# A change to a kernel

A Trainium2 kernel in Tile for eight cores. Each change is traced through the code before it is run; then its result is given, and at the end why.

## The inputs

From the reference program:

~~~python
kernel_name = 'mk_adaln_d1_jaxref_r4_b2df3d'
~~~

The reference program's inputs, by name, type and shape, before any split over the cores:

~~~text
L0_attn_x: bfloat16 [2, 2048, 256]
L0_attn_Wq: bfloat16 [256, 256]
L0_attn_bq: bfloat16 [256]
L0_attn_Aq: bfloat16 [8, 256]
L0_attn_Bq: bfloat16 [256, 8]
L0_attn_Wk: bfloat16 [256, 256]
L0_attn_bk: bfloat16 [256]
L0_attn_Ak: bfloat16 [8, 256]
L0_attn_Bk: bfloat16 [256, 8]
L0_attn_Wv: bfloat16 [256, 256]
L0_attn_bv: bfloat16 [256]
L0_attn_Av: bfloat16 [8, 256]
L0_attn_Bv: bfloat16 [256, 8]
L0_attn_Wo: bfloat16 [256, 256]
L0_attn_bo: bfloat16 [256]
L0_attn_Ao: bfloat16 [8, 256]
L0_attn_Bo: bfloat16 [256, 8]
L0_ffn_gate_w: bfloat16 [8, 256]
L0_ffn_shared_gate: bfloat16 [512, 256]
L0_ffn_shared_up: bfloat16 [512, 256]
L0_ffn_shared_down: bfloat16 [256, 512]
L0_ffn_r_gate: bfloat16 [8, 512, 256]
L0_ffn_r_up: bfloat16 [8, 512, 256]
L0_ffn_r_down: bfloat16 [8, 256, 512]
L0_c: bfloat16 [2, 256]
L0_wmod: bfloat16 [256, 1536]
~~~

## The kernel

This version passes the check below.

~~~python
import numpy as np
import concourse.bass as bass
import concourse.tile as tile
from concourse import mybir
dt = mybir.dt
AF = mybir.ActivationFunctionType
OP = mybir.AluOpType
F32, F16, BF, I32 = dt.float32, dt.float16, dt.bfloat16, dt.int32
KAPPA = 3.6
EPS = 1e-5
SQRT_MAGIC = 532487669.0
NQ = 128
FLOOR = 0
NBS = (3, 2)
def input_shard_spec():
    return {"L0_attn_x": ("core_a", None, None), "L0_c": ("core_a", None)}
def _constants():
    c = np.zeros((128, 4 * 128 + 2), np.float32)
    c[:, 0:128] = np.eye(128)
    for r in range(4):
        a = 32 * r
        c[a : a + 16, 128 + a + 16] = 1.0
        c[a : a + 16, 256 + a : 256 + a + 16] = KAPPA * KAPPA
        c[a + 16, 384 + a : 384 + a + 32] = 1.0
        c[a + 16, 512] = 1.0
        c[a + 16, 513] = -1.0
    return c.astype(mybir.dt.np(BF))
def kernel(tc: tile.TileContext, ins: dict, outs: list) -> None:
    nc = tc.nc
    P = "L0_attn_"
    x_d = ins[P + "x"]
    out_d = outs[0]
    PS = bass.MemoryType.PSUM
    ET = mybir.EngineType
    with (
        nc.allow_low_precision(reason="16-bit operands of matmuls"),
        tc.manual_schedule(),
        tc.tile_pool(name="sb", bufs=1) as sb,
        tc.tile_pool(name="pp", bufs=5) as pp,
        tc.tile_pool(name="psS", bufs=1, space=PS) as psS,
        tc.tile_pool(name="psA", bufs=1, space=PS) as psA,
        tc.tile_pool(name="psM", bufs=1, space=PS) as psM,
    ):
        wk_cm = tc.tile_pool(name="wk", bufs=2)
        wk = wk_cm.__enter__()
        pro_cm = tc.tile_pool(name="pro", bufs=1)
        pro = pro_cm.__enter__()
        cols = [0]
        cost = [0.0]
        def mm(o, lhsT, rhs, **kw):
            n = 1
            for d in rhs.shape[1:]:
                n *= d
            cols[0] += n
            cost[0] += n / 1.95
            nc.tensor.matmul(o, lhsT, rhs, skip_group_check=True, **kw)
        heat = sb.tile([128, 128], BF, name="heat")
        nc.vector.memset(heat[:], 0.0)
        both = [True]
        turn_no = [0]
        def bank(shape, dtype, name, tag=None):
            if tag is None:
                turn_no[0] += 1
                tag = "mh"[turn_no[0] % 2] if both[0] else "m"
            esz = 2 if dtype in (F16, BF) else 4
            return psM.tile(shape, dtype, name=name, tag=tag, padded_shape=[128, 2048 // esz] if len(shape) == 2 else [128, shape[1], 2048 // esz // shape[1]])
        def warm(n, t=None):
            if n > 0:
                if t is None:
                    t = bank([128, 4, 128], F32, "warm")[:]
                many = heat[:].rearrange("p (o m) -> p o m", o=1).to_broadcast([128, 4, 128])
                for _ in range(n):
                    mm(t, heat[:], many, start=True, stop=True)
        pid = nc.sync.partition_id()
        X = [pro.tile([128, 4, 256], BF, name=f"X{j}") for j in range(4)]
        WT = {n: pro.tile([128, 2, 256], BF, name="WT" + n) for n in "kqv"}
        Wo = pro.tile([128, 2, 256], BF, name="Wo")
        pair_of = {"k": ("kq", 0), "q": ("kq", 1), "v": ("vo", 0), "o": ("vo", 1)}
        A2, B2 = {}, {}
        for p2 in ("kq", "vo"):
            A2[p2] = pro.tile([64, 256], BF, name="A2" + p2)
            B2[p2] = pro.tile([128, 2, 2, 32], BF, name="B2" + p2)
            nc.vector.memset(B2[p2][:], 0.0)
        def load_x(j):
            src = x_d[0, bass.ds(((pid + j) % 4) * 512, 512), :]
            nc.sync.dma_start(X[j][:], src.rearrange("(t p) d -> p t d", p=128))
        def load_a(eng, n):
            p2, i = pair_of[n]
            eng.dma_start(A2[p2][32 * i : 32 * i + 8, :], ins[P + "A" + n][:, :])
        def load_b(eng, n):
            p2, i = pair_of[n]
            eng.dma_start(B2[p2][:, :, i, 0:8], ins[P + "B" + n][:, :].rearrange("(t p) c -> p t c", p=128))
        wmod = pro.tile([128, 2, 1536], BF, name="wmod")
        wm_src = ins["L0_wmod"][:, :].rearrange("(t p) c -> p t c", p=128)
        rows = {}
        for n in ("bq", "bv"):
            rows[n] = pro.tile([1, 16, 32], BF, name="row" + n)
            nc.vector.memset(rows[n][:], 0.0)
        def load_row(n):
            nc.gpsimd.dma_start(rows[n][:, :, 0:16], ins[P + n][:].rearrange("(o h d) -> o h d", o=1, d=16))
        tab = sb.tile([128, 514], BF, name="tab")
        nc.gpsimd.dma_start(tab[:], nc.inline_tensor(_constants(), name="cst_tab")[:])
        idb, s1, kmask = tab[:, 0:128], tab[:, 128:256], tab[:, 256:384]
        cc_ = pro.tile([128, 2], BF, name="cc_")
        nc.scalar.dma_start(cc_[:], ins["L0_c"][0, :].rearrange("(t p) -> p t", p=128))
        load_x(0)
        load_b(nc.scalar, "k")
        load_b(nc.scalar, "q")
        nc.scalar.preload_act_table_set("exp_and_others")
        nc.gpsimd.dma_start(wmod[:, :, 0:512], wm_src[:, :, 0:512])
        nc.sync.dma_start_transpose(WT["k"][:], ins[P + "Wk"][:, :])
        nc.sync.dma_start_transpose(WT["q"][:], ins[P + "Wq"][:, :])
        load_a(nc.gpsimd, "k")
        load_a(nc.gpsimd, "q")
        load_row("bq")
        load_b(nc.gpsimd, "v")
        load_b(nc.gpsimd, "o")
        load_a(nc.gpsimd, "v")
        load_a(nc.gpsimd, "o")
        nc.sync.dma_start_transpose(WT["v"][:], ins[P + "Wv"][:, :])
        load_x(1)
        load_x(2)
        load_x(3)
        nc.sync.dma_start(wmod[:, :, 512:1536], wm_src[:, :, 512:1536])
        nc.sync.dma_start(Wo[:], ins[P + "Wo"][:, :].rearrange("(t p) c -> p t c", p=128))
        bq_row = rows["bq"][:].rearrange("o h d -> o (h d)")
        bv_row = rows["bv"][:].rearrange("o h d -> o (h d)")
        bo_bc = pro.tile([128, 256], BF, name="bo_bc")
        gwn = pro.tile([8, 256], BF, name="gwn")
        def load_rest():
            load_row("bv")
            nc.gpsimd.dma_start(bo_bc[:], ins[P + "bo"][:].partition_broadcast(128))
            nc.gpsimd.dma_start(gwn[:], ins["L0_ffn_gate_w"][:, :])
        wgT = sb.tile([128, 2, 4608], BF, name="wgT")
        wuT = sb.tile([128, 2, 4608], BF, name="wuT")
        wdT = sb.tile([128, 4, 2304], BF, name="wdT")
        for dst, rn, sn in ((wgT, "r_gate", "shared_gate"), (wuT, "r_up", "shared_up")):
            nc.sync.dma_start_transpose(dst[:, :, 4096:4608], ins["L0_ffn_" + sn][:, :])
            nc.sync.dma_start_transpose(dst[:, :, 0:4096], ins["L0_ffn_" + rn][:, :, :].rearrange("e f h -> (e f) h"))
        nc.sync.dma_start_transpose(wdT[:, :, 2048:2304], ins["L0_ffn_shared_down"][:, :])
        nc.sync.dma_start_transpose(wdT[:, :, 0:2048], ins["L0_ffn_r_down"][:, :, :].rearrange("e h f -> (e h) f"))
        wkT = pro.tile([128, 2, 16, 32], F16, name="wkT")
        wqT = pro.tile([128, 2, 16, 32], F16, name="wqT")
        wks = pro.tile([128, 2, 16, 32], F16, name="wks", tag="wks")
        for t in (wkT, wqT, wks):
            nc.vector.memset(t[:], 0.0)
        ones = sb.tile([128, 128], BF, name="ones")
        nc.vector.memset(ones[:], 1.0)
        V = [sb.tile([128, 4, 302], BF, name=f"V{j}") for j in range(4)]
        def vh(j):
            return V[j][:, :, 0:288].rearrange("p t (h d) -> p t h d", d=18)
        def v_pad(j, eng):
            eng.memset(vh(j)[:, :, :, 16:18], 1.0)
            eng.memset(V[j][:, :, 288:302], 0.0)
        mhalf = sb.tile([128, 4], F32, name="mhalf")
        nc.gpsimd.memset(mhalf[:], -0.5)
        id16 = sb.tile([128, 128], F16, name="id16")
        nc.vector.tensor_copy(id16[:], idb)
        sgn = sb.tile([128, 2], F32, name="sgn")
        nc.vector.tensor_copy(sgn[:], tab[:, 512:514])
        kone, qneg = sgn[:, 0:1], sgn[:, 1:2]
        selF = sb.tile([128, 128], F32, name="selF")
        th = pro.tile([128, 2], F32, name="th")
        sc2 = pro.tile([128, 2], F16, name="sc2")
        sa = sb.tile([128, 2], F32, name="sa")
        ca1 = sb.tile([128, 2], F32, name="ca1")
        ca2 = sb.tile([128, 2], F32, name="ca2")
        def mod_cols(mp, ms):
            for k, m in enumerate(ms):
                for h in range(2):
                    for t in range(2):
                        nc.tensor.matmul(
                            mp[:, 2 * k + h : 2 * k + h + 1],
                            wmod[:, t, 256 * m + 128 * h : 256 * m + 128 * h + 128],
                            sc2[:, t : t + 1],
                            start=(t == 0),
                            stop=(t == 1),
                            skip_group_check=True,
                        )
        bt = {p2: pro.tile([64, 256], BF, name="bt" + p2) for p2 in ("kq", "vo")}
        def lora_bt(p2, bp):
            for t in range(2):
                mm(bp[:, 128 * t : 128 * t + 128], B2[p2][:, t].rearrange("p n r -> p (n r)"), idb, start=True, stop=True)
            nc.vector.tensor_copy(bt[p2][:], bp)
        def lora(n, o, a_t=None):
            p2, i = pair_of[n]
            rows_ = slice(32 * i, 32 * i + 8)
            for cc in range(2):
                mm(o[:, cc, :], A2[p2][rows_, 128 * cc : 128 * cc + 128], bt[p2][rows_, :], start=True, stop=True, tile_position=(32 * i, 0))
        def w_out(dst, n, o):
            nc.vector.scalar_tensor_tensor(out=dst, in0=o, scalar=2.0, in1=WT[n][:].rearrange("p c (h d) -> p c h d", d=16), op0=OP.mult, op1=OP.add)
        gm = pro.tile([128, 4, 128], F16, name="gm")
        st = pro.tile([128, 16, 6], F32, name="st")
        mv = pro.tile([128, 16, 2], F32, name="mv")
        rs = pro.tile([128, 16], F32, name="rs")
        nm = pro.tile([128, 16], F32, name="nm")
        zt = {}
        def zb(t):
            if t // 4 not in zt:
                zt[t // 4] = pro.tile([128, 4, 256], F16, name="z", bufs=2)
            return zt[t // 4][:, t % 4, :]
        hT = {0: pro.tile([128, 2, 512], F16, name="hT0")}
        def stats(t):
            nc.vector.bn_stats(st[:, t, :], X[t // 4][:, t % 4, :])
            nc.vector.bn_aggr(mv[:, t, :], st[:, t, :])
        def rstd(t0, t1):
            nc.gpsimd.tensor_scalar(out=rs[:, t0:t1], in0=mv[:, t0:t1, 1], scalar1=EPS, scalar2=None, op0=OP.add)
            nc.gpsimd.tensor_tensor(out=rs[:, t0:t1], in0=rs[:, t0:t1], in1=mhalf[:, 0 : t1 - t0], op=OP.pow)
            nc.gpsimd.tensor_scalar(out=nm[:, t0:t1], in0=mv[:, t0:t1, 0], scalar1=-1.0, scalar2=None, op0=OP.mult)
            nc.gpsimd.tensor_mul(nm[:, t0:t1], nm[:, t0:t1], rs[:, t0:t1])
        def norm(t, eng):
            xt = X[t // 4][:, t % 4, :]
            if eng == "act":
                nc.scalar.activation(zb(t), xt, AF.Identity, scale=rs[:, t : t + 1], bias=nm[:, t : t + 1])
            else:
                nc.gpsimd.tensor_scalar(
                    out=zb(t), in0=xt, scalar1=rs[:, t : t + 1], scalar2=nm[:, t : t + 1], op0=OP.mult, op1=OP.add
                )
        def flip(t, tp):
            for cc in range(2):
                nc.tensor.transpose(tp[:, cc, 128 * (t % 4) : 128 * (t % 4) + 128], zb(t)[:, 128 * cc : 128 * cc + 128], id16[:])
        def modulate(j, tp, a, b, act):
            for cc in range(2):
                if act:
                    nc.scalar.activation(hT[j][:, cc, a:b], tp[:, cc, a:b], AF.Identity, scale=ca1[:, cc : cc + 1], bias=sa[:, cc : cc + 1])
                else:
                    nc.vector.tensor_scalar(
                        out=hT[j][:, cc, a:b], in0=tp[:, cc, a:b], scalar1=ca1[:, cc : cc + 1], scalar2=sa[:, cc : cc + 1], op0=OP.mult, op1=OP.add
                    )
        kT = [[sb.tile([128, 512], F16, name=f"kT{g}_{j}") for j in range(4)] for g in range(4)]
        qT = [sb.tile([128, 4, NQ], F16, name=f"qT{c}") for c in range(4)]
        done = set()
        def hw(w, cc, g):
            return w[:, cc, 4 * g : 4 * g + 4, :].rearrange("p h d -> p (h d)")
        def proj_q(c, g0, ng):
            gs = range(g0, g0 + ng)
            qp = bank([128, ng, NQ], F32, "qp")
            for g in gs:
                for cc in range(2):
                    mm(qp[:, g - g0, :], hw(wqT, cc, g), hT[0][:, cc, NQ * c : NQ * c + NQ], start=(cc == 0), stop=False)
                mm(qp[:, g - g0, :], bq_row[:, 128 * g : 128 * g + 128], ones[0:1, 0:NQ], start=False, stop=True)
            qq = pro.tile([128, 4 - g0, NQ], F16, name="qq", tag=f"qq{g0}")[:, 0:ng, :]
            nc.vector.tensor_scalar(out=qq, in0=qp[:], scalar1=0.25, scalar2=None, op0=OP.mult)
            yield Gap(2)
            gq = bank([128, ng, NQ], F32, "gq")
            for g in gs:
                mm(gq[:, g - g0, :], gm[:, g, :], qq[:, g - g0, :], start=True, stop=True)
            tq = pro.tile([128, 4 - g0, NQ], BF, name="tq", tag=f"tq{g0}")[:, 0:ng, :]
            nc.vector.tensor_mul(tq, gq[:], qq)
            yield Gap(2)
            uq = bank([128, ng, NQ], F32, "uq")
            mm(uq[:], s1, tq, start=True, stop=True)
            mr = pro.tile([128, 4 - g0, NQ], F32, name="mr", tag=f"mr{g0}")[:, 0:ng, :]
            nc.vector.tensor_scalar(
                out=mr.bitcast(I32), in0=uq[:].bitcast(I32), scalar1=0.5, scalar2=SQRT_MAGIC, op0=OP.mult, op1=OP.add
            )
            nc.vector.scalar_tensor_tensor(out=qT[c][:, g0 : g0 + ng, :], in0=mr, scalar=qneg, in1=qq, op0=OP.mult, op1=OP.add)
            done.update(("q", c, g) for g in gs)
            yield Gap(2)
        def k_mm(o, g, j):
            for cc in range(2):
                mm(o, hw(wkT, cc, g), hT[j][:, cc, :], start=(cc == 0), stop=(cc == 1))
        def k_out(o, g, j, act):
            if act:
                nc.scalar.activation(kT[g][j][:], o, AF.Identity, bias=kone)
            else:
                nc.vector.tensor_scalar(out=kT[g][j][:], in0=o, scalar1=kone, scalar2=None, op0=OP.add)
            done.add(("k", g, j))
        def proj_k(g, j):
            kp = bank([128, 512], F32, "kp")
            k_mm(kp[:], g, j)
            k_out(kp[:], g, j, False)
            yield Gap()
        wvT = pro.tile([128, 2, 256], F16, name="wvT")
        def wv_prep():
            wpv = bank([128, 2, 256], F32, "wpv")
            lora_bt("vo", wpv[0:64, 0, :])
            yield Gap(2)
            wpv = bank([128, 2, 256], F32, "wpv")
            lora("v", wpv)
            nc.vector.scalar_tensor_tensor(out=wvT[:], in0=wpv[:], scalar=2.0, in1=WT["v"][:], op0=OP.mult, op1=OP.add)
            yield Gap()
        def proj_v(j):
            for t in (0, 2):
                vp = bank([128, 512], F32, "vp")
                for i in range(2):
                    for cc in range(2):
                        mm(vp[:, 256 * i : 256 * i + 256], hT[j][:, cc, 128 * (t + i) : 128 * (t + i) + 128], wvT[:, cc, :], start=(cc == 0), stop=(cc == 1))
                nc.vector.tensor_copy(vh(j)[:, t : t + 2, :, 0:16], vp[:].rearrange("p (t h d) -> p t h d", t=2, d=16))
                yield Gap()
            done.add(("v", j))
        def ln(j, eng="pool"):
            t0 = 4 * j
            for t in range(t0, t0 + 4):
                stats(t)
            rstd(t0, t0 + 4)
            for t in range(t0, t0 + 4):
                norm(t, eng)
            yield Gap(0, False)
        def block(j):
            hT[j] = pro.tile([128, 2, 512], F16, name="hT", bufs=2)
            tp = bank([128, 2, 512], F16, "tp")
            for t in range(4 * j, 4 * j + 4):
                flip(t, tp)
            modulate(j, tp, 0, 512, False)
            yield Gap(2)
            for g in range(4):
                yield from proj_k(g, j)
            yield from proj_v(j)
        ga_bc = sb.tile([128, 256], F32, name="ga_bc")
        gb_bc = sb.tile([128, 256], F32, name="gb_bc")
        woT = sb.tile([128, 4, 256], F16, name="woT")
        xr = sb.tile([128, 4, 256], F32, name="xr")
        gwT = sb.tile([128, 2, 8], BF, name="gwT")
        sbm = sb.tile([128, 2], F32, name="sbm")
        cb1 = sb.tile([128, 2], F32, name="cb1")
        iota = sb.tile([128, 8], F32, name="iota")
        def gate_bc(dst, m, half):
            g_ = bank([128, 256], F32, "g_")
            for t in range(2):
                mm(g_[:], sc2[:, t : t + 1].to_broadcast([128, 128]), wmod[:, t, 256 * m : 256 * m + 256], start=(t == 0), stop=(t == 1))
            gv = pro.tile([128, 256], F32, name="gv", tag="t256", bufs=3)
            nc.vector.tensor_scalar(out=gv[:], in0=g_[:], scalar1=0.5, scalar2=None, op0=OP.mult)
            sg = pro.tile([128, 256], F32, name="sg", tag="t256", bufs=3)
            one = 0.5 if half else 1.0
            nc.gpsimd.tensor_scalar(out=sg[:], in0=gv[:], scalar1=0.0, scalar2=2.0 * one, op0=OP.is_ge, op1=OP.mult)
            ng = pro.tile([128, 256], F32, name="ng", tag="t256", bufs=3)
            nc.gpsimd.tensor_scalar(out=ng[:], in0=gv[:], scalar1=-1.0, scalar2=0.25, op0=OP.mult, op1=OP.max)
            nc.vector.tensor_tensor(out=ng[:], in0=gv[:], in1=ng[:], op=OP.max)
            nc.vector.scalar_tensor_tensor(out=dst[:], in0=sg[:], scalar=-one, in1=ng[:], op0=OP.add, op1=OP.mult)
        def late():
            for e in range(8):
                nc.gpsimd.memset(iota[:, e : e + 1], float(e))
            Wop = pro.tile([128, 2, 16, 32], BF, name="Wop", tag="wks")
            nc.gpsimd.memset(Wop[:], 0.0)
            nc.gpsimd.tensor_copy(Wop[:, :, :, 0:16], Wo[:].rearrange("p t (h d) -> p t h d", d=16))
            Aop = pro.tile([64, 16, 32], BF, name="Aop")
            nc.gpsimd.memset(Aop[:], 0.0)
            nc.gpsimd.tensor_copy(Aop[32:40, :, 0:16], A2["vo"][32:40, :].rearrange("p (h d) -> p h d", d=16))
            bto = pro.tile([64, 256], BF, name="bto")
            nc.gpsimd.tensor_scalar(out=bto[32:40, :], in0=bt["vo"][32:40, :], scalar1=2.0, scalar2=None, op0=OP.mult)
            mp2 = bank([128, 512], F32, "mp2")
            mod_cols(mp2[:, 0:4], (3, 4))
            nc.vector.tensor_scalar(out=sbm[:], in0=mp2[:, 0:2], scalar1=0.5, scalar2=None, op0=OP.mult)
            nc.vector.tensor_scalar(out=cb1[:], in0=mp2[:, 2:4], scalar1=0.5, scalar2=1.0, op0=OP.mult, op1=OP.add)
            yield Gap()
            gate_bc(ga_bc, 2, False)
            yield Gap()
            gate_bc(gb_bc, 5, True)
            yield Gap()
            for g0 in (0, 2):
                op_ = bank([128, 2, 256], F32, "op_")
                for g in (g0, g0 + 1):
                    for ot in range(2):
                        o = op_[:, g - g0, 128 * ot : 128 * ot + 128]
                        mm(o, Wop[:, ot, 4 * g : 4 * g + 4, :].rearrange("p h d -> p (h d)"), idb, start=True, stop=False)
                        mm(
                            o, Aop[32:40, 4 * g : 4 * g + 4, :].rearrange("p h d -> p (h d)"), bto[32:40, 128 * ot : 128 * ot + 128],
                            start=False, stop=True, tile_position=(32, 0),
                        )
                nc.vector.tensor_mul(woT[:, g0 : g0 + 2, :], op_[:], ga_bc[:].rearrange("p (o c) -> p o c", o=1).to_broadcast([128, 2, 256]))
                yield Gap()
            bvp = bank([128, 4], F32, "bvp")
            for g in range(4):
                mm(bvp[:, g : g + 1], bv_row[:, 128 * g : 128 * g + 128], ones[0:1, 0:1], start=True, stop=True)
            bvc = pro.tile([128, 4], F16, name="bvc")
            nc.vector.tensor_copy(bvc[:], bvp[:])
            yield Gap(2)
            bop = bank([128, 256], F32, "bop")
            for g in range(4):
                mm(bop[:], bvc[:, g : g + 1].to_broadcast([128, 128]), woT[:, g, :], start=(g == 0), stop=(g == 3))
            gbo = pro.tile([128, 256], F32, name="gbo", tag="t256", bufs=3)
            gb1 = pro.tile([128, 256], F32, name="gb1", tag="t256", bufs=3)
            nc.gpsimd.tensor_mul(gb1[:], ga_bc[:], bo_bc[:])
            nc.vector.tensor_add(gbo[:], gb1[:], bop[:])
            for t in range(4):
                nc.gpsimd.tensor_add(xr[:, t, :], X[0][:, t, :], gbo[:])
            yield Gap()
            gwp = bank([128, 2, 8], BF, "gwp")
            for cc in range(2):
                nc.tensor.transpose(gwp[:, cc, :], gwn[:, 128 * cc : 128 * cc + 128], idb[0:8, 0:8])
            nc.vector.tensor_copy(gwT[:], gwp[:])
            done.add("late")
            yield Gap()
        class Gap:
            def __init__(self, after=0, bank=True, light=False, key=None):
                self.after, self.bank, self.light, self.key = after, bank, light, key
        lites, fins, bg, side, prep, heavy = [], [], [], [], [], []
        now = [0]
        turns = [0]
        gaps = {}
        def ready(gen, force):
            at, gap = gaps.get(id(gen), (0, Gap()))
            return (force or at <= now[0]) and (gap.key is None or gap.key in done)
        def piece(lists, force=False, only_light=False):
            for q in lists:
                while q and ready(q[0], force):
                    gen = q[0]
                    if only_light and not gaps.get(id(gen), (0, Gap()))[1].light:
                        break
                    try:
                        tok = next(gen)
                    except StopIteration:
                        q.pop(0)
                        gaps.pop(id(gen), None)
                        continue
                    gaps[id(gen)] = (now[0] + tok.after, tok)
                    turns[0] += tok.bank
                    return True
            return False
        every_list = [lites, fins, bg, side, prep, heavy]
        heavy_left = [0]
        def fill(left, most):
            n0 = cols[0]
            piece([lites])
            if both[0]:
                turns[0] = 0
                while turns[0] < most and piece([fins, bg, side, prep]):
                    pass
                if prep_ready[0]:
                    both[0] = False
            else:
                nh = max(2, -(-heavy_left[0] // max(int(left), 1)))
                nh = min(nh, 4)
                for k in range(nh):
                    if k < 2:
                        piece([fins, prep, side, bg])
                    if heavy_left[0] > 0:
                        piece([heavy])
            warm((FLOOR - (cols[0] - n0) + 511) // 512)
        def lightly():
            while piece(every_list, only_light=True):
                pass
        def need(key):
            while key not in done:
                order = [lites, side, fins, bg, prep, heavy] if key[0] == "q" else every_list
                assert piece(order, force=True), key
        def drain():
            while piece(every_list, force=True):
                pass
        prep_ready = [False]
        ov = out_d[:, :, :].rearrange("b (i k p) d -> p (b i) k d", i=4, k=4, p=128)
        def gather(c, mine):
            every = wk.tile([128, 8, 256], BF, name="every", bufs=1)
            with tc.collective(replica_groups=[list(range(8))], shared_outs=[every[:]], sems=1) as cc:
                (recv,) = cc.sems
                cc.remote_dma_broadcast_einops(every[:], mine[:], remote_sem=recv, repeat="R p f -> S p R f")
                cc.wait_inc(recv, 16, acquire=[every[:]])
            for h in range(2):
                eng = nc.scalar if h and c == 3 else nc.sync
                eng.dma_start(ov[:, 4 * h : 4 * h + 4, c, :], every[:, 4 * h : 4 * h + 4, :])
        state = {}
        wide_i = [0]
        def ptile(c, shape, dtype, name, tag=None):
            if c == 3:
                n = int(np.prod(shape[1:]))
                esz = 2 if dtype in (F16, BF) else 4
                k = wide_i[0] = (wide_i[0] + 1) % 4
                if k < 2:
                    t = psS.tile([128, NBS[k] * 2048 // esz], dtype, name=name, tag=f"S{k}")[0 : shape[0], 0:n]
                    return t.rearrange("p (a b) -> p a b", a=shape[1]) if len(shape) == 3 else t
                return bank(shape, dtype, name, "mh"[k - 2])[:]
            return bank(shape, dtype, name, tag)[:]
        def silu_in(c, gu):
            if c == 3:
                return gu
            gc = wk.tile([128, 4, NQ], F32, name="gc")
            nc.vector.tensor_copy(gc[:], gu)
            return gc[:]
        def silu_out(gc, Ad, f0, key):
            t_ = wk.tile([128, 2, NQ], F32, name="t_")
            nc.scalar.activation(t_[:], gc[:, 0:2, :], AF.Tanh, scale=0.5)
            gs = wk.tile([128, 2, NQ], F32, name="gs")
            nc.vector.scalar_tensor_tensor(out=gs[:], in0=t_[:], scalar=1.0, in1=gc[:, 0:2, :], op0=OP.add, op1=OP.mult)
            nc.vector.tensor_mul(Ad[:, f0 : f0 + 2, :], gs[:], gc[:, 2:4, :])
            if key:
                done.add(key)
        def prepare(c, On):
            nq = NQ
            ap = ptile(c, [128, 256], F32, "ap")
            for g in range(4):
                mm(ap, On[g][:], woT[:, g, :], start=(g == 0), stop=(g == 3))
            x1 = wk.tile([128, 256], F32, name="x1")
            nc.vector.tensor_add(x1[:], ap, xr[:, c, :])
            s2 = wk.tile([128, 6], F32, name="s2")
            m2 = wk.tile([128, 2], F32, name="m2")
            r2 = wk.tile([128, 1], F32, name="r2")
            v2 = wk.tile([128, 1], F32, name="v2")
            nc.vector.bn_stats(s2[:], x1[:])
            nc.vector.bn_aggr(m2[:], s2[:])
            nc.vector.tensor_scalar(out=v2[:], in0=m2[:, 1:2], scalar1=EPS, scalar2=None, op0=OP.add)
            nc.gpsimd.tensor_tensor(out=r2[:], in0=v2[:], in1=mhalf[:, 0:1], op=OP.pow)
            yield Gap(2, light=True)
            z2 = wk.tile([128, 256], F16, name="z2")
            nc.vector.tensor_scalar(out=z2[:], in0=x1[:], scalar1=m2[:, 0:1], scalar2=r2[:, 0:1], op0=OP.subtract, op1=OP.mult)
            yield Gap(1, False)
            tp2 = ptile(c, [128, 2, 128], F16, "tp2")
            h2T = wk.tile([128, 2, nq], F16, name="h2T")
            for cc in range(2):
                nc.tensor.transpose(tp2[:, cc, :], z2[:, 128 * cc : 128 * cc + 128], id16[:])
            for cc in range(2):
                nc.vector.tensor_scalar(
                    out=h2T[:, cc, :], in0=tp2[:, cc, :], scalar1=cb1[:, cc : cc + 1], scalar2=sbm[:, cc : cc + 1], op0=OP.mult, op1=OP.add
                )
            yield Gap(1)
            lp = ptile(c, [128, 8], F32, "lp")
            for cc in range(2):
                mm(lp, h2T[:, cc, :], gwT[:, cc, :], start=(cc == 0), stop=(cc == 1))
            lg = wk.tile([128, 8], F32, name="lg")
            nc.vector.tensor_copy(lg[:], lp)
            m8 = wk.tile([128, 8], F32, name="m8")
            nc.vector.max(m8[:], lg[:])
            i8 = wk.tile([128, 8], dt.uint32, name="i8")
            nc.vector.max_index(i8[:], m8[:], lg[:])
            i1 = wk.tile([128, 1], F32, name="i1")
            nc.vector.tensor_copy(i1[:], i8[:, 0:1])
            w9 = wk.tile([128, 9], F16, name="w9")
            nc.vector.tensor_scalar(out=w9[:, 0:8], in0=iota[:], scalar1=i1[:, 0:1], scalar2=None, op0=OP.is_equal)
            sg1 = wk.tile([128, 1], F32, name="sg1")
            def score():
                yield Gap(2, False, True)
                nc.scalar.activation(sg1[:], m8[:, 0:1], AF.Tanh, scale=0.5)
                nc.vector.tensor_scalar(out=w9[:, 8:9], in0=sg1[:], scalar1=0.5, scalar2=0.5, op0=OP.mult, op1=OP.add)
                done.add(("w9", c))
            later(score())
            yield Gap()
            As = wk.tile([128, 4, nq], BF, name="As")
            for f0 in (0, 2):
                gu = ptile(c, [128, 4, nq], F32, "gu")
                for k, wt in ((0, wgT), (1, wuT)):
                    for ft in (f0, f0 + 1):
                        for cc in range(2):
                            mm(
                                gu[:, 2 * k + ft - f0, :], wt[:, cc, 4096 + 128 * ft : 4096 + 128 * ft + 128], h2T[:, cc, :],
                                start=(cc == 0), stop=(cc == 1),
                            )
                later(silu_task(c, gu, As, f0, None))
                yield Gap(0, key=("w9", c) if f0 else None)
            M = wk.tile([128, 9, nq], F16, name="M")
            order = [8] + list(range(8))
            for e0 in range(0, 9, 4):
                es = order[e0 : e0 + 4]
                bp_ = ptile(c, [128, 4, nq], F32, "bp_")
                for k, e in enumerate(es):
                    mm(bp_[:, k, :], w9[:, e : e + 1].to_broadcast([128, 128]), id16[:], start=True, stop=True)
                if e0 == 0:
                    nc.vector.tensor_copy(M[:, 8, :], bp_[:, 0, :])
                    nc.vector.tensor_copy(M[:, 0:3, :], bp_[:, 1:4, :])
                else:
                    nc.vector.tensor_copy(M[:, es[0] : es[-1] + 1, :], bp_[:, 0 : len(es), :])
                yield Gap(0, light=(e0 == 8), key=("gu", c - 1) if e0 == 8 and c else None)
            xs = wk.tile([128, 2, nq], F16, name="xs")
            nc.vector.tensor_mul(xs[:], h2T[:], M[:, 8:9, :].to_broadcast([128, 2, nq]))
            xe = wk.tile([128, 8, 2, nq], F16, name="xe", bufs=1)
            for e in range(8):
                nc.vector.tensor_mul(xe[:, e], xs[:], M[:, e : e + 1, :].to_broadcast([128, 2, nq]))
                if e == 3:
                    yield Gap(1, False, True)
            state[c] = (x1, As, M, xe)
            done.add(("prep", c))
        def later(gen):
            tok = next(gen)
            gaps[id(gen)] = (now[0] + tok.after, tok)
            lites.append(gen)
        def silu_task(c, gu, Ad, f0, key):
            gc = silu_in(c, gu)
            yield Gap(2 if c < 3 else 0, False, True)
            silu_out(gc, Ad, f0, key)
        def experts(c):
            nq = NQ
            prep_ready[0] = True
            x1, As, M, xe = state[c]
            Ar = wk.tile([128, 4, nq], BF, name="Ar")
            for f0 in (0, 2):
                gu = ptile(c, [128, 4, nq], F32, "gu", "h")
                for k, wt in ((0, wgT), (1, wuT)):
                    for ft in (f0, f0 + 1):
                        for e in range(8):
                            for cc in range(2):
                                mm(
                                    gu[:, 2 * k + ft - f0, :], wt[:, cc, 512 * e + 128 * ft : 512 * e + 128 * ft + 128], xe[:, e, cc, :],
                                    start=(e == 0 and cc == 0), stop=(e == 7 and cc == 1),
                                )
                            if e % 4 == 3 and not (e == 7 and ft == f0 + 1 and k == 1):
                                heavy_left[0] -= 1
                                if c or f0 or k:
                                    yield Gap(0, False)
                later(silu_task(c, gu, Ar, f0, ("Ar", c, f0)))
                if f0:
                    done.add(("gu", c))
                heavy_left[0] -= 1
                yield Gap(0, False, light=bool(f0), key=("Ar", c, 2) if f0 else None)
            Ae = wk.tile([128, 8, 4, nq], BF, name="Ae", bufs=1)
            for e in range(8):
                nc.vector.tensor_mul(Ae[:, e], Ar[:], M[:, e : e + 1, :].to_broadcast([128, 4, nq]))
            yield Gap(0, False)
            yp = ptile(c, [128, 256], F32, "yp", "h")
            for ft in range(4):
                mm(yp, As[:, ft, :], wdT[:, ft, 2048:2304], start=(ft == 0), stop=False)
            heavy_left[0] -= 1
            yield Gap(0, False)
            for e in range(8):
                for ft in range(4):
                    mm(yp, Ae[:, e, ft, :], wdT[:, ft, 256 * e : 256 * e + 256], start=False, stop=(e == 7 and ft == 3))
                heavy_left[0] -= 1
                if e < 7:
                    yield Gap(0, False)
            t1 = wk.tile([128, 256], F32, name="t1")
            nc.vector.tensor_mul(t1[:], yp, gb_bc[:])
            mine = wk.tile([128, 256], BF, name="mine")
            nc.vector.tensor_add(mine[:], t1[:], x1[:])
            gather(c, mine)
            done.add(("heavy", c))
            yield Gap(0, False)
        def gated(key, make):
            yield Gap(0, False, key=key)
            yield from make()
        pend = []
        parity = [1]
        LAG = 2
        def attend(c, units, av, On):
            def finish(g):
                osb = wk.tile([128, NQ], F32, name="osb", bufs=3)
                nc.vector.tensor_copy(osb[:], av[:, g, :])
                yield Gap(1, False)
                dp = bank([128, NQ], F32, "dp")
                mm(dp[:], selF[:], osb[:], start=True, stop=True)
                cols[0] += 3 * NQ
                rec = wk.tile([128, NQ], F32, name="rec")
                nc.vector.reciprocal(rec[:], dp[:])
                on = wk.tile([128, NQ], F16, name="on", bufs=8)
                nc.vector.tensor_mul(on[:], osb[:], rec[:])
                On[g] = on
                yield Gap()
            seen = set()
            def flush(quad):
                g, j = quad[0][0], quad[0][1]
                need(("v", j))
                for kk in range(4):
                    for (g, j, r, Pt, n) in quad:
                        first = r not in seen if c == 0 else (j == 0 and kk == 0)
                        seen.add(r)
                        nc.tensor.matmul(
                            av[32 * r : 32 * r + 32, g, :],
                            V[j][:, kk, 18 * (4 * g + r) : 18 * (4 * g + r) + 32],
                            Pt[:, n, kk * NQ : (kk + 1) * NQ],
                            start=first,
                            stop=(j == 3 and kk == 3),
                            tile_position=(0, 32 * r),
                            skip_group_check=True,
                        )
                if j == 3:
                    f = finish(g)
                    gap = next(f)
                    gaps[id(f)] = (now[0] + gap.after, gap)
                    fins.append(f)
            i = 0
            while i < len(units):
                par = parity[0] = 1 - parity[0]
                us = units[i : i + NBS[par]]
                i += len(us)
                for (g, j, r) in us:
                    need(("q", c, g))
                    need(("k", g, j))
                S = psS.tile([128, NBS[par], 512], F32, name="S", tag=f"S{par}")
                for kk in range(4):
                    for n, (g, j, r) in enumerate(us):
                        nc.tensor.matmul(
                            S[:, n, kk * NQ : (kk + 1) * NQ],
                            kT[g][j][32 * r : 32 * r + 17, kk * 128 : (kk + 1) * 128],
                            qT[c][32 * r : 32 * r + 17, g, :],
                            start=True,
                            stop=True,
                            tile_position=(32 * r, 0),
                            skip_group_check=True,
                        )
                Pt = pp.tile([128, NBS[par], 512], BF, name="Pt", tag=f"P{par}", bufs=3)
                nc.scalar.activation(Pt[:, 0 : len(us), :], S[:, 0 : len(us), :], AF.Exp)
                for n, (g, j, r) in enumerate(us):
                    if r == 0:
                        pend.append((flush, []))
                    pend[-1][1].append((g, j, r, Pt, n))
                    age[len(pend) and id(pend[-1][1])] = now[0]
                now[0] += 1
                if par == 0:
                    fill((len(units) - i) / 5.0, 3 if c == 0 else 2)
                else:
                    while pend and len(pend[0][1]) == 4 and age[id(pend[0][1])] <= now[0] - 3:
                        f, quad = pend.pop(0)
                        f(quad)
                    lightly()
        age = {}
        T1 = psS.tile([128, 3, 512], F32, name="T1", tag="S0")
        T2 = psS.tile([128, 2, 512], F32, name="T2", tag="S1")
        tp0 = psA.tile([128, 2, 512], F16, name="tp0", tag="av", padded_shape=[128, 2, 512])
        wpk = T1[:, 1, :].rearrange("p (c o) -> p c o", c=2)
        wpq = T1[:, 2, :].rearrange("p (c o) -> p c o", c=2)
        warm(10)
        nc.scalar.activation(th[:], cc_[:], AF.Tanh, scale=0.5)
        nc.vector.scalar_tensor_tensor(out=sc2[:], in0=th[:], scalar=1.0, in1=cc_[:], op0=OP.add, op1=OP.mult)
        stats(0)
        v0 = pro.tile([128, 1], F32, name="v0")
        nc.vector.tensor_scalar(out=v0[:], in0=mv[:, 0, 1:2], scalar1=EPS, scalar2=None, op0=OP.add)
        nc.gpsimd.tensor_tensor(out=rs[:, 0:1], in0=v0[:], in1=mhalf[:, 0:1], op=OP.pow)
        lora_bt("kq", T1[0:64, 0, 0:256])
        lora("k", wpk)
        stats(1)
        lora("q", wpq)
        warm(4, T1[:, 0, :].rearrange("p (a b) -> p a b", a=4))
        w_out(wkT[:, :, :, 0:16], "k", wpk.rearrange("p c (h d) -> p c h d", d=16))
        mod_cols(T2[:, 1, :], (0, 1))
        nc.vector.tensor_scalar(out=zb(0), in0=X[0][:, 0, :], scalar1=mv[:, 0, 0:1], scalar2=rs[:, 0:1], op0=OP.subtract, op1=OP.mult)
        w_out(wqT[:, :, :, 0:16], "q", wpq.rearrange("p c (h d) -> p c h d", d=16))
        nc.vector.tensor_scalar(out=ca1[:], in0=T2[:, 1, 2:4], scalar1=0.5, scalar2=1.0, op0=OP.mult, op1=OP.add)
        nc.vector.tensor_scalar(out=sa[:], in0=T2[:, 1, 0:2], scalar1=0.5, scalar2=None, op0=OP.mult)
        nc.vector.tensor_mul(ca2[:], ca1[:], ca1[:])
        for cc in range(2):
            nc.scalar.activation(wks[:, cc, :, 0:16], wkT[:, cc, :, 0:16], AF.Copy, scale=ca2[:, cc : cc + 1])
        stats(2)
        stats(3)
        rstd(1, 4)
        warm(4, T1[:, 0, :].rearrange("p (a b) -> p a b", a=4))
        flip(0, tp0)
        warm(3, T1[:, 0, :].rearrange("p (a b) -> p a b", a=4))
        modulate(0, tp0, 0, 128, False)
        gp = T2[:, 0, :].rearrange("p (g m) -> p g m", g=4)
        qa, qb = proj_q(0, 0, 2), proj_q(0, 2, 2)
        for g in range(4):
            for cc in range(2):
                mm(gp[:, g, :], hw(wkT, cc, g), hw(wks, cc, g), start=(cc == 0), stop=(cc == 1))
        for t in range(1, 4):
            norm(t, "act")
        next(qa)
        warm(3, T1[:, 0, :].rearrange("p (a b) -> p a b", a=4))
        nc.vector.tensor_mul(gm[:], gp, kmask.rearrange("p (o m) -> p o m", o=1).to_broadcast([128, 4, 128]))
        for t in range(1, 4):
            flip(t, tp0)
        modulate(0, tp0, 128, 512, True)
        next(qa)
        next(qb)
        warm(3, T1[:, 0, :].rearrange("p (a b) -> p a b", a=4))
        next(qa)
        T3 = psS.tile([128, 2, 512], F32, name="T3", tag="S1")
        for g in range(2):
            k_mm(T3[:, g, :], g, 0)
        k_out(T3[:, 0, :], 0, 0, True)
        k_out(T3[:, 1, :], 1, 0, True)
        next(qb)
        next(qb)
        warm(6, T1[:, 0, :].rearrange("p (a b) -> p a b", a=4))
        v_pad(0, nc.gpsimd)
        wv = wv_prep()
        next(wv)
        for _ in ln(1):
            pass
        next(wv)
        nc.gpsimd.tensor_copy(selF[:], tab[:, 384:512])
        v_pad(1, nc.gpsimd)
        def pads():
            load_rest()
            v_pad(2, nc.gpsimd)
            v_pad(3, nc.gpsimd)
            yield Gap(0, False)
        bg.extend(
            [proj_k(2, 0), proj_k(3, 0), proj_v(0), ln(2), block(1), pads(), ln(3), block(2), block(3)]
        )
        side.extend([proj_q(1, 0, 4), late(), proj_q(2, 0, 4), proj_q(3, 0, 4)])
        by_block = [(g, j, r) for j in range(4) for g in range(4) for r in range(4)]
        by_group = [(g, j, r) for g in range(4) for j in range(4) for r in range(4)]
        for c in range(4):
            av = psA.tile([128, 4, NQ], F32, name="av", tag="av")
            On = {}
            if c == 0:
                attend(0, by_block, av, On)
            else:
                attend(c, by_group, av, On)
            while pend:
                f, quad = pend.pop(0)
                f(quad)
            p = gated("late" if c == 0 else ("heavy", c - 2) if c > 1 else None, lambda c=c, On=On: prepare(c, On))
            h = gated(("prep", c), lambda c=c: experts(c))
            for q, gen in ((prep, p), (heavy, h)):
                tok = next(gen)
                gaps[id(gen)] = (now[0], tok)
                q.append(gen)
            heavy_left[0] += 25
        drain()
        pro_cm.__exit__(None, None, None)
        wk_cm.__exit__(None, None, None)
~~~

## The check

Each version is built for the chip and then run in the instruction-level simulator with its race detector on. The run must end, and the outputs must be finite and agree with the reference within bounds. A version can fail by a data race, a semaphore race, a deadlock, NaN or inf, wrong values, a read of memory that it has not written, or a refusal by the build. The simulator fills memory that was never written with NaN and refuses most reads of bytes that still belong to an earlier tile. Tile gives a tile its slot at its first write; tiles of one tag take their slots in the order in which the code first writes them, while other ready work may be reordered; a deadlock over slots is found when the kernel is built.

## Change 1, to the kernel above

~~~diff
--- before.py
+++ after.py
@@ -413,12 +413,12 @@
         def fill(left, most):
             n0 = cols[0]
             piece([lites])
+            if heavy and ready(heavy[0], False):
+                both[0] = False
             if both[0]:
                 turns[0] = 0
                 while turns[0] < most and piece([fins, bg, side, prep]):
                     pass
-                if prep_ready[0]:
-                    both[0] = False
             else:
                 nh = max(2, -(-heavy_left[0] // max(int(left), 1)))
                 nh = min(nh, 4)
@@ -436,9 +436,14 @@
                 order = [lites, side, fins, bg, prep, heavy] if key[0] == "q" else every_list
                 assert piece(order, force=True), key
         def drain():
-            while piece(every_list, force=True):
-                pass
-        prep_ready = [False]
+            while True:
+                a = piece([lites], force=True)
+                a = piece([fins, bg, side, prep], force=True) or a
+                if heavy:
+                    a = piece([lites], force=True) or a
+                    a = piece([heavy], force=True) or a
+                if not a:
+                    break
         ov = out_d[:, :, :].rearrange("b (i k p) d -> p (b i) k d", i=4, k=4, p=128)
         def gather(c, mine):
             every = wk.tile([128, 8, 256], BF, name="every", bufs=1)
@@ -455,11 +460,11 @@
             if c == 3:
                 n = int(np.prod(shape[1:]))
                 esz = 2 if dtype in (F16, BF) else 4
-                k = wide_i[0] = (wide_i[0] + 1) % 4
+                k = wide_i[0] = (wide_i[0] + 1) % 3
                 if k < 2:
                     t = psS.tile([128, NBS[k] * 2048 // esz], dtype, name=name, tag=f"S{k}")[0 : shape[0], 0:n]
                     return t.rearrange("p (a b) -> p a b", a=shape[1]) if len(shape) == 3 else t
-                return bank(shape, dtype, name, "mh"[k - 2])[:]
+                return bank(shape, dtype, name, "h" if tag else "m")[:]
             return bank(shape, dtype, name, tag)[:]
         def silu_in(c, gu):
             if c == 3:
@@ -568,7 +573,6 @@
             silu_out(gc, Ad, f0, key)
         def experts(c):
             nq = NQ
-            prep_ready[0] = True
             x1, As, M, xe = state[c]
             Ar = wk.tile([128, 4, nq], BF, name="Ar")
             for f0 in (0, 2):
~~~

### Trace

**Step 1. The hunks.**
- `fill`: `both[0]` falls when `heavy and ready(heavy[0], False)`, tested before the branch. It fell after a branch on `prep_ready[0]`. This decides psM tags `m` and `h`.
- `drain`: a loop of lites, one piece of fins/bg/side/prep, lites, one heavy piece. `prep_ready` goes.
- `ptile`, only for c == 3: the cycle is modulo 3 (S1, psM, S0). The psM tag is `h` if a tag was given, else `m`.
- `experts`: the `prep_ready[0] = True` line goes. No other use of that name is left.

**Step 2. What the first hunk really alters.** In the earlier code the `both` branch of `fill` never ran `heavy`, and `lightly` stops at the gate because `gated` yields a Gap with light False. So experts ran only from a forced call, in practice the drain. Now experts interleave with attention of c = 1..3. The suspects are banks held across yields, tiles with few buffers whose readers are emitted later, and the order of keys.

**Step 3. Can two users share bank `h` while an expert sum is open?** `gu = ptile(c, ..., "gu", "h")` stays open over several yields. With `both[0]` False, `bank` gives every untagged tile `m`. The flag falls in the same `fill` before the first `piece([heavy])` and nothing sets it again. Of the forced callers, `need` reaches `heavy` only when all other lists have nothing ready, and step 5 finds no forced call. At the fall, earlier `h` tiles are already evacuated in program order: proj_q, late, block and `finish` emit the reader before their yield, and `silu_in` copies `gu` at once for c < 3. Closed.

**Step 4. The tight tile: `gc`, bufs=2.** `silu_in` writes `gc` on VectorE at once, but its readers come from a lite two `now` ticks later (`Gap(2 if c < 3 else 0, False, True)`). A third `gc` before the first lite would put a VectorE copy ahead of the VectorE reads that must free its slot, which would be a deadlock. One fill can run two prepare pieces and up to four heavy pieces, so three is conceivable. The schedule has to be walked.

**Step 5. Walk of c = 0 and c = 1.** Each c has 26 iterations and 13 fills; c = 0 fills at now 1, 3, ..., 25. bg holds 25 bank turns and ends at fill 10. late ends at fill 13, with fin 0 done. K and V blocks always precede their use, so `need` forces nothing. `heavy_left` becomes 25, which equals 8 + 8 + 1 + 8 chunks.

c = 1 fills at 27, 29, ..., 51:
- 27: fins 1 and 2. 29: fin 3, proj_q(2). 31: proj_q, `ap`. 33: proj_q, `z2`. 35: proj_q(3), `tp2`. 37: fin 0, proj_q. 39: proj_q, `lp`.
- 41: `score` lite, then both shared `gu`s: two `gc`, due at 43. Heavy is not ready, so the count stays 2.
- 43: both lites run, fin, `bp_`. 45: two `bp_`. 46: light `xe` half. 47: `("prep", 0)` done.
- 49: heavy ready, `both` False, nh = 4. The first piece holds five chunks (no yield for k = 0), then 6, 7, 8: one `gc`, due 51.
- 51: lite, then chunks 1 to 4 of f0 = 2.

**Step 6. c = 2, fills at 53 to 77, where overlap is greatest.** `heavy_left` = 13 + 25 = 38.
- 53: fin 3, `ap` of prepare(1), chunks 5 to 8; `("gu", 0)` set; one `gc`.
- 55: lite sets `("Ar", 0, 2)`; `z2`; `Ae`, shared down, e0, e1.
- 57: `tp2`; e2 to e5.
- 59: nh = 3: `lp`, e6, `gu` (one `gc`), e7 and `gather(0)`; h1 is not ready.
- 61: lites (score, then silu), second `gu`, `bp_`: one `gc`.
- 63, 65: `bp_`s, then `xe`. 66: `("prep", 1)`.
- 67 to 77: h1 in fours; `gc` at 69 and 73, one each; two chunks remain.

Three `gc` never stand open together.

**Step 7. c = 3.** 79: nh = ceil(27/12) = 3: fin 3, e6, `ap` of prepare(2) (its gate `("heavy", 0)` is set), e7 and `gather(1)`. Then the pattern of c = 2 repeats, with `gu`s at 85 and 87, and h2 from 93. Two chunks are left for the drain. The count of open `gc` is again at most one here.

**Step 8. Other slots.** `xe` has bufs=1: `xe` of c is written after the Gap with `key=("gu", c - 1)`, by which time all its TensorE readers are emitted. `x1`, `As`, `M` have bufs=2: prepare(2) waits on `("heavy", 0)` and prepare(3) on `("heavy", 1)`. `on` has bufs=8: tiles of c = 2 reuse those of c = 0, read by `ap` at 31; c = 3 reuses those of c = 1, read at 53. `Ae` has bufs=1 and its writers follow the previous expert's matmuls in emission. As is written before `yp` reads it, since lites are FIFO and the `Ar` key comes later.

**Step 9. The drain.** `piece([lites], force=True)` hits StopIteration and continues, so one call empties the list although it returns False. Every gu piece is followed by such a call before the next heavy or prep piece. Could the loop break early? A generator that ends returns False, but its key is set earlier: `("prep", 3)` is set inside the prep piece and heavy is tried afterwards in the same trip; `("heavy", 2)` gates nothing. After the last gather, heavy yields once, then ends. All work is emitted.

**Step 10. `ptile` for c = 3.** In the drain the order is ap S1, tp2 m, lp S0, gu S1, gu m, bp_ S0, bp_ S1, bp_ m, expert gu S0, expert gu S1, yp h. Here `silu_in` returns PSUM itself, so the lite must precede reuse: gu on S1 is read before bp_ takes S1, and gu on m before bp_ takes m, by the lites call. e7 of h2 holds `h` while prepare(3) uses only S and `m`. The old modulo 4 would have put prepare(3) on `h` beside it; the new line avoids that. Each slice begins its slot and is at most 2048 bytes, one bank. The Trainium skill's PSUM page says a first matmul clears the written bits over the whole bank on the 32-partition quadrants it writes; the open sums sit alone in theirs.

**Step 11. Gathers now fall inside attention.** `every` has bufs=1 and is reacquired through `tc.collective` with `shared_outs=[every[:]]`; the calls keep the order c = 0..3 on every core. How the ready signal is built is not printed. Output DMAs on sync follow all loads, so nothing needed later queues behind them.

**Step 12. Weighing.** No bank, slot or key fails. The riskiest access is the third `gc` copy; the walk keeps at most two open, and `piece([lites])` at the head of `fill` frees them. The remaining doubt is a slip in the hand schedule or in the collective overlapping attention. The forecast is a pass.

Verdict before the run: it passes the check (chance of passing: 83 in 100).

### Result

The version passed the check.

## Why change 1 passed

A near version deadlocked:

~~~text
concourse.bass_interp.DeadlockException: Deadlock detected!
Tile lp_4171 (needed by I-4172, InstMatmult from kernel.py::56) is waiting for a slot of tag 'h' of pool 'psM' (bufs=1); all of that tag's slots are held by yp_4014.
If the tiles on a line above must be live at the same time, raise bufs= for their tag or give some of them another tag.
Core 0, ins I-4173, InstMatmult from kernel.py::56 deadlocked waiting for instruction I-4172, InstMatmult from kernel.py::56 to start in instruction I-4173
Core 0, ins I-4175, InstTensorCopy from kernel.py::509 deadlocked waiting for instruction I-4173, InstMatmult from kernel.py::56 to complete in instruction I-4175
[cut]
~~~

From that version to this one:

~~~diff
--- before.py
+++ after.py
@@ -437,6 +437,12 @@
                 assert piece(order, force=True), key
         def drain():
-            while piece(every_list, force=True):
-                pass
+            while True:
+                a = piece([lites], force=True)
+                a = piece([fins, bg, side, prep], force=True) or a
+                if heavy:
+                    a = piece([lites], force=True) or a
+                    a = piece([heavy], force=True) or a
+                if not a:
+                    break
         ov = out_d[:, :, :].rearrange("b (i k p) d -> p (b i) k d", i=4, k=4, p=128)
         def gather(c, mine):
@@ -455,9 +461,9 @@
                 n = int(np.prod(shape[1:]))
                 esz = 2 if dtype in (F16, BF) else 4
-                k = wide_i[0] = (wide_i[0] + 1) % 4
+                k = wide_i[0] = (wide_i[0] + 1) % 3
                 if k < 2:
                     t = psS.tile([128, NBS[k] * 2048 // esz], dtype, name=name, tag=f"S{k}")[0 : shape[0], 0:n]
                     return t.rearrange("p (a b) -> p a b", a=shape[1]) if len(shape) == 3 else t
-                return bank(shape, dtype, name, "mh"[k - 2])[:]
+                return bank(shape, dtype, name, "h" if tag else "m")[:]
             return bank(shape, dtype, name, tag)[:]
         def silu_in(c, gu):
~~~

The easiest place to break is the drain, where the last expert sum is still open. By the walk, the last fill leaves `experts(2)` with e6 and e7 unwritten, so `yp` holds the one slot of tag `h`. VectorE's `tensor_mul(t1[:], yp, gb_bc[:])`, which frees it, is not yet emitted.

The near version's `while piece(every_list, force=True)` takes `prep` before `heavy`, so `prepare(3)` runs first. With `% 4` and `"mh"[k - 2]` its third tile falls on `h`: `ap` S1, `tp2` `m`, `lp` `h`. The message says so: `lp_4171` waits for a slot of tag 'h' "held by yp_4014"; that this is the `yp` of c = 2 is likely. The release would come only from work emitted after `lp`.

Two edits prevent it. The new drain emits one heavy piece per trip: e6 beside fin 3, then e7 and its read beside `ap`. And `% 3` with `"h" if tag else "m"` keeps untagged tiles off `h`, so `lp` lands on S0. Either alone looks sufficient for this pair (not run).

The rule comes from the settled facts, the message and `tc.manual_schedule()`, which keeps each engine to the written order: a slot is taken at first write and returns only after the earlier tile's last access, so a bufs=1 tag must not be rewritten before that access is emitted where the access, or work it depends on, stands behind the new write on its engine.

On a chip. No chip run of this version is shown, and a pass in the simulator leaves that open.

The trace in hindsight. The forecast was right. Step 10 decided it, with step 9: it names `h`, the open sum of h2 and `prepare(3)`, the pair in the message. One sentence there is wrong for the printed drain: "The old modulo 4 would have put prepare(3) on `h` beside it". Under the new drain only `ap`, on S1, is emitted before the `yp` read in trip 2, and `lp` comes three trips after `ap`; the clash needs the old drain order as well. The counts in steps 4 to 8 recompute: 13 fills per c, 25 chunks, two `gc` open at most, two chunks left. The pass settles step 4's third `gc` and step 11's overlapped gathers for the simulator. Step 11 rested on unprinted collective code.

To carry over. When a change leaves a PSUM sum open across generator yields, list the tiles that the final drain emits before that sum's read, and check that none takes its bufs=1 tag.
